# A change to a kernel

A Trainium2 kernel in raw Bass. Each change is traced through the code before it is run; then its result is given, and at the end why.

## The inputs

From the reference program:

~~~python
kernel_name = 'mk_xattn_seq_d2_seqx_r4_7123b8'
~~~

The reference program's inputs, by name, type and shape:

~~~text
x: float32 [8, 112, 512]
ctx_2048: float32 [8, 375, 512]
mask_Bx1xSxS2_ff0: float32 [8, 1, 112, 375]
L0_xattn_Wq: float32 [512, 512]
L0_xattn_bq: float32 [512]
L0_xattn_Wk: float32 [512, 128]
L0_xattn_bk: float32 [128]
L0_xattn_Wv: float32 [512, 128]
L0_xattn_bv: float32 [128]
L0_xattn_Wo: float32 [512, 512]
L0_xattn_bo: float32 [512]
L0_xattn_gamma: float32 [512]
L0_xattn_beta: float32 [512]
L1_xattn_ln1_scale: float32 [512]
L1_xattn_ln1_offset: float32 [512]
L1_xattn_wq1: float32 [512, 2048]
L1_xattn_bq1: float32 [2048]
L1_xattn_wk1: float32 [512, 2048]
L1_xattn_bk1: float32 [2048]
L1_xattn_wv1: float32 [512, 2048]
L1_xattn_bv1: float32 [2048]
L1_xattn_wo1: float32 [2048, 512]
L1_xattn_bo1: float32 [512]
L1_xattn_bias_k1: float32 [1, 1, 16, 128]
L1_xattn_bias_v1: float32 [1, 1, 16, 128]
L1_xattn_ln2_scale: float32 [512]
L1_xattn_ln2_offset: float32 [512]
L1_xattn_wq2: float32 [512, 2048]
L1_xattn_bq2: float32 [2048]
L1_xattn_wk2: float32 [512, 2048]
L1_xattn_bk2: float32 [2048]
L1_xattn_wv2: float32 [512, 2048]
L1_xattn_bv2: float32 [2048]
L1_xattn_wo2: float32 [2048, 512]
L1_xattn_bo2: float32 [512]
L1_xattn_bias_k2: float32 [1, 1, 16, 128]
L1_xattn_bias_v2: float32 [1, 1, 16, 128]
L1_xattn_ln_mlp_scale: float32 [512]
L1_xattn_ln_mlp_offset: float32 [512]
L1_xattn_w_fc1: float32 [512, 2048]
L1_xattn_b_fc1: float32 [2048]
L1_xattn_w_fc2: float32 [2048, 512]
L1_xattn_b_fc2: float32 [512]
~~~

## The kernel

This version passes the check below. Parts that the changes do not touch are left out, as marked.

~~~python
from contextlib import ExitStack
import concourse.bass as bass
from concourse import mybir
F32 = mybir.dt.float32
F32R = mybir.dt.float32r
ALU = mybir.AluOpType
ACT = mybir.ActivationFunctionType
AX_X = mybir.AxisListType.X
P = 128
B, L, S, D = 8, 112, 375, 512
HALVES = 2
HB = B // HALVES
T = HB * L
DC = D // P
SC = 3
KC = S // SC
SK = S + 1
NH0, HD0 = 32, 16
C0 = 4
HPC = NH0 // C0
KV2 = 2
ATT = 2
NH1, HD1 = 16, 128
G1 = 4
HPG = NH1 // G1
GW = HPG * HD1
NG = ATT * G1
MLPG = 4
# ... lines 29 to 32 left out
PJ, SCR, TP = 3, 2, 2
# ... lines 34 to 71 left out
def group_units(a, g):
# ... lines 73 to 79 left out
    for c in range(DC):
        names.append(("r", HB - 1, c))
        if g == G1 - 1 and c % 2 == 1:
            names.append(("x", NORMED_LAST[c // 2]))
    return names + [("v", 1, h) for h in range(HPG)] + [("o", 2), ("o", 3)]
PRE = [places(pre_units(half)) for half in range(HALVES)]
PRE_MID = [places(pre_mids(half)) for half in range(HALVES)]
# ... lines 87 to 93 stand in the diff
PJ_AT, MID_AT = [], []
pj_at, mid_at = 0, 0
for half in range(HALVES):
    at, mid = {"pre": pj_at}, {"pre": mid_at}
    at["l0"], mid["l0"] = at["pre"] + padded(len(PRE[half])), mid["pre"] + len(PRE[half])
    at["w0"], mid["w0"] = at["l0"], mid["l0"]
    pj_at, mid_at = at["w0"] + padded(HB), mid["w0"]
# ... lines 101 to 110 left out
    MID_AT.append(mid)
NT, NQUAD = C0 * HB * HPC, C0 * HB * HPC // 4
SC_A, SC_GU = NT, HB * HPG
SC_H = SC_A + NG * SC_GU
AUX = []
for n in range(NT):
    AUX += [L0_AT[n]] if n in L0_AT else []
# ... lines 118 to 129 stand in the diff
WB_H, WK_H = B_M + MLPG // 2, K_M + MLPG // 2
FREE_K = WK_H - 1
WO_H = 1 + NG + MLPG
# ... lines 133 to 136 left out
RAW_X = RAW_Q + DC
RAW_W0 = RAW_X + DC
RAW_A = RAW_W0 + DC
RAW_GU = 4 * DC
# ... lines 141 to 154 left out
AT_ON = HB * S
AT_OT = AT_ON + P + 1
NAT = 2 * SC * D
NQ = NAT // DC
RH = DC * HPG * L2
V0 = 1 + 2 * HD0
VB = SC * 8 * V0
def xattn_program(nc, x, x_t, ctx_t, mask, wq0, wk0, wv0, wo0, wq, wk, wv, wo, w1, w2,
# ... lines 163 to 166 left out
    q_dram = nc.dram_tensor("queries0_scratch", (HALVES, C0, HPC, 2, 2, HD0, T), F32, kind="Internal").ap()
    rows8_dram = nc.dram_tensor("bias_rows_scratch", (2, NG, GW), F32, kind="Internal").ap()
    nat_dram = nc.dram_tensor("nat_scratch", (B, P, NAT), F32, kind="Internal").ap()
    with ExitStack() as ctx:
        def sb(name, shape, dt=F32):
            return ctx.enter_context(nc.sbuf_tensor(name, shape, dt))
        def sem(name):
            return ctx.enter_context(nc.semaphore(name))
# ... lines 175 to 179 left out
        qo = sb("qo", [P, 2 * HPG, T], F32R)
# ... lines 181 to 197 left out
        ln_cur, neg_max, inv_sum = few[:, 0:8], few[:, 8:16], few[:, 16:24]
# ... lines 199 to 208 left out
        o_t = xacc[0:V0, AT_OT:AT_OT + T]
        o_nat = xacc[:, AT_ON:AT_ON + P].rearrange("p (h d) -> p h d", d=HD0)
# ... lines 211 to 215 left out
        ot0 = [rr[:, i * C0 * T:(i + 1) * C0 * T].rearrange("p (c t) -> p c t", c=C0) for i in range(2)]
        at_pt0 = 2 * C0 * T
        pt0 = [[pt_hi[:], pt_lo[:]],
# ... lines 219 to 221 left out
        q0_split = [rr[:, at_q0 + e * T:at_q0 + (e + 1) * T] for e in range(2)]
        k0_split = [[f[:, 2 * D + e * SK:2 * D + (e + 1) * SK] for e in range(2)] for f in flat["k"]]
        v0 = [t.rearrange("p (s k d) -> p s k d", s=SC, k=8) for t in
              [nat[:, b * VB:(b + 1) * VB] for b in range(HB - 1)] + [k_lo[:].rearrange("p h n -> p (h n)")[:, 0:VB]]]
        wk0_parts = [f[:, 0:D] for f in flat["k"]]
# ... lines 227 to 241 stand in the diff
        raw_ready = [sem("raw_ready0"), sem("raw_ready1")]
        raw_free = [sem("raw_free0"), sem("raw_free1")]
        q_scaled = sem("q_scaled")
        split_hi, raw_scaled = sem("split_hi"), sem("raw_scaled")
        w_ready = {n: sem(f"w{n}_ready") for n in "bko"}
        w_free = {n: sem(f"w{n}_free") for n in "bko"}
        tok_ready, ctx_ready = sem("tok_ready"), sem("ctx_ready")
        ctx_hi_ready = sem("ctx_hi_ready")
        ctx_in = [sem(f"ctx_in{b}") for b in range(HB)]
        ctx_copied = sem("ctx_copied")
        nat_out = [sem("nat_out0"), sem("nat_out1")]
        nat_in = [sem(f"nat_in{c}") for c in range(DC)]
# ... lines 254 to 260 stand in the diff
            sem("ln_chain"), sem("std_ready"), sem("xn_ready"), sem("ln_t"), sem("ln_hi"), sem("ln_par"))
        moments_ready, ln_inv = sem("moments_ready"), sem("ln_inv")
        ln_lo = sem("ln_lo")
        post_ln, bias_added, stats_ready = sem("post_ln"), sem("bias_added"), sem("stats_ready")
        post_inv = sem("post_inv")
        mask_in, bo_in, rows_ready, out_done = sem("mask_in"), sem("bo_in"), sem("rows_ready"), sem("out_done")
        x_in = [sem(f"x_in{b}") for b in range(HB)]
        setup_dma, setup_dve, setup_pool, setup_bv, bx_out = (
            sem("setup_dma"), sem("setup_dve"), sem("setup_pool"), sem("setup_bv"), sem("bx_out"))
        pool_passed, dve_passed, pe_passed, sp_passed, act_passed = (
            sem("pool_passed"), sem("dve_passed"), sem("pe_passed"), sem("sp_passed"), sem("act_passed"))
        first_ctx = [t[:, 0:DC * S].rearrange("p (c n) -> p c n", c=DC) for t in (xacc, probs_flat)]
        came = [[first_ctx[b % 2] for b in range(HB)], [ctx_lo[:, :, b, 0:S].bitcast(F32) for b in range(HB)]]
        rows8 = [t[:].rearrange("p h n -> p (h n)")[0:NG, i * GW:(i + 1) * GW].bitcast(F32)
                 for t, i in ((pt_hi, 0), (pt_hi, 1))]
        row8 = xacc[0:NG, 1536 + SK:1536 + SK + P]
        block = ctx.enter_context(nc.Block())
        @block.sync
        def _(sp):
            sp.dma_start(prm, prm_in).then_inc(setup_dma, 16)
            sp.dma_start(rows8_dram[0], bias_v).then_inc(rows8_in, 16)
            sp.dma_start(rows8_dram[1], bv).then_inc(rows8_in, 16)
            for c in range(C0):
                at = PRM_C + 4 + 3 * ((c - 1) % C0)
                bias0 = prm_in[0:KV2 * 2 * HD0, at:at + 1].rearrange("(k e d) n -> k e d n", k=KV2, e=2)[:, 0, :, :]
# ... lines 286 to 293 left out
            def load_rows(n, w, rows, cols):
                for c in range(DC):
                    load(n + c, w[rows + c * P:rows + (c + 1) * P, cols:cols + GW], (1, GW))
            for hf in range(HALVES):
# ... lines 298 to 302 left out
                def load_q(ag):
                    load_rows(base + RAW_A + ag * RAW_GU + DC, wq, ag // G1 * D, ag % G1 * GW)
# ... lines 305 to 311 left out
                def load_keys0(c, b):
                    if c == 0:
                        sp.wait_ge(k0_out[b % 2], (hf * 2 + b // 2 + 1) * 64)
                    else:
                        sp.wait_ge(sc_ready, hf * SC_H + (c - 1) * HB * HPC + (b + 1) * HPC)
                    sp.sem_inc(sp_passed, 1)
                    sp.dma_start(k_hi[:, b, :].bitcast(F32),
                                 k_dram[hf, b, 2 * c:2 * c + 2].rearrange("g r e d n -> (g r e d) n")).then_inc(k0_in[b], 16)
                def store_queries0(c, split, n):
                    sp.wait_ge(split, n)
# ... lines 322 to 338 stand in the diff
                    return at["pre"] + pre[name] + 1
# ... lines 340 to 342 left out
                load_rows(base, wk0, 0, 0)
                for i in range(2):
                    load(base + RAW_V + i, wv0[2 * i * P:(2 * i + 2) * P, :].rearrange("(c p) n -> p c n", p=P), (2, P))
                if hf == 0:
                    sp.wait_ge(rows8_in, 32)
                    sp.sem_inc(sp_passed, 1)
# ... lines 349 to 358 left out
                for c in range(DC):
                    load(base + RAW_X + c, x_t[c * P:(c + 1) * P, hf * T:(hf + 1) * T], (1, T))
# ... lines 361 to 363 left out
                if hf == 0:
                    store_nat(0, 1, pre_freed("n", 1, SC - 1))
                    store_keys0(1, *pre_split("k", 1))
# ... lines 367 to 374 stand in the diff
                    sp.wait_ge(setup_bv, 3 * HPG)
                    for r, f in enumerate((flat["o"][0], flat["o"][1], flat["o"][0])):
                        sp.dma_start(bx_dram[:, r, :], f[0:NG, :].bitcast(F32)).then_inc(bx_out, 16)
                    store_nat(0, 3, pre_freed("n", 3, SC - 1))
# ... lines 379 to 412 stand in the diff
                        for r, part in enumerate((pt_hi, pt_hi, pt_lo)):
                            sp.dma_start(ex[r * HPG:(r + 1) * HPG, cols].bitcast(F32),
                                         part[KC:KC + 1, :, (SC - 1) * L:SC * L].bitcast(F32)).then_inc(ex_in, 16)
# ... lines 416 to 419 left out
                    sp.sem_inc(sp_passed, 1)
# ... lines 421 to 448 left out
        def _(pool):
# ... lines 450 to 457 left out
            for s in raw_free:
                pool.sem_inc(s, 1)
            def split_free(n, shape, hi, lo, signal, k, done, keep=False, scaled=None):
# ... lines 461 to 465 left out
                pool.sem_inc(pool_passed, 1)
                if scaled is not None:
                    nc.gpsimd.tensor_scalar(src, src, SCALE1, 0.0, ALU.mult, ALU.add).then_inc(q_scaled, 1)
                    pool.wait_ge(q_scaled, scaled)
                nc.gpsimd.tensor_scalar(hi, src, 1.0, 0.0, ALU.mult, ALU.add).then_inc(split_hi, 1)
                pool.wait_ge(split_hi, n + 1)
                nc.gpsimd.tensor_tensor(lo, src, hi.bitcast(F32), ALU.subtract).then_inc(signal, k)
# ... lines 473 to 481 stand in the diff
                for c in range(DC):
                    slot = (n + c) % 2
                    src = raw[:, slot, :].rearrange("p (c r k e d) -> p c r k e d", c=C0, r=2, k=KV2, e=2)[:, :, 0, :, 0, :]
                    hi, lo = (f[:, c * P:(c + 1) * P].rearrange("p (c k d) -> p c k d", c=C0, k=KV2) for f in wk0_parts)
                    pool.wait_ge(raw_ready[slot], ((n + c) // 2 + 1) * 16)
                    nc.gpsimd.tensor_scalar(src, src, SCALE0, 0.0, ALU.mult, ALU.add).then_inc(raw_scaled, 1)
                    pool.wait_ge(raw_scaled, scaled + c + 1)
                    nc.gpsimd.tensor_scalar(hi, src, 1.0, 0.0, ALU.mult, ALU.add).then_inc(split_hi, 1)
                    pool.wait_ge(split_hi, n + c + 1)
                    nc.gpsimd.tensor_tensor(lo, src, hi.bitcast(F32), ALU.subtract).then_inc(w_ready["k"], 1)
                    pool.wait_ge(w_ready["k"], use * DC + c + 1)
                    pool.sem_inc(raw_free[slot], 1)
            def values0(n, use):
                for i in range(2):
                    hi, lo = (f[:, 2 * P * i:2 * P * (i + 1)].rearrange("p (c n) -> p c n", n=P) for f in wv0_parts)
                    split_free(n + i, (2, P), hi, lo, w_ready["k"], 2, use * DC + 2 * (i + 1))
            for hf in range(HALVES):
                base = hf * RAW_H
                use_b, use_k, free_k = hf * WB_H, hf * WK_H, hf * FREE_K
                pool.wait_ge(w_free["k"], free_k + 1)
# ... lines 502 to 506 left out
                for c in range(DC):
                    split_free(base + RAW_X + c, (1, T), h_hi[:, c, :], h_lo[:, c, :], tok_ready, 1, hf * DC + c + 1)
                    if hf == 0 and c == 0:
                        nc.gpsimd.memset(bx[:].bitcast(F32), 0.0)
# ... lines 511 to 524 stand in the diff
                    nc.gpsimd.tensor_tensor(xa[0:L, b, :], xa[0:L, b, :], tmp[0][0:L, :], ALU.add).then_inc(bias_added, 1)
                pool.wait_ge(bias_added, hf * 16 + HB)
                nl = hf * NL
                for b in range(HB):
# ... lines 529 to 531 left out
                    nc.gpsimd.tensor_scalar(tmp[0][0:L, :], xa[0:L, b, :], mean_var[0:L, b, 0:1],
                                            rstd[0:L, b:b + 1], ALU.subtract, ALU.mult).then_inc(xn_ready, 1)
                pool.wait_ge(post_ln, (hf + 1) * 2 * HB)
                for s in raw_free:
                    pool.sem_inc(s, 1)
# ... lines 537 to 543 left out
                for m in range(MLPG):
                    mb = base + RAW_M + m * 2 * DC
                    slot, use = w1_use(hf, m)
# ... lines 547 to 549 left out
        def _(pe):
# ... lines 551 to 555 left out
            def transpose(dst, src, parts):
                return nc.tensor.transpose(dst, src, ident[0:parts, 0:parts])
            def natural(half, b, base, k=1):
                pe.wait_ge(ctx_in[b], half * 16 + 16)
                for s in range(SC):
                    pe.wait_ge(pj_free, base + s + 1)
                    for c in range(DC):
                        last = transpose(pj[(base + s) % PJ][0:KC, c * P:(c + 1) * P],
# ... lines 564 to 593 left out
            for hf in range(HALVES):
                at, pre = PJ_AT[hf], PRE[hf]
                pjb = at["pre"]
                def keys0(b, bank, ready, free, n, chunks=range(DC)):
                    if chunks[0] == 0:
                        if hf == 0:
                            pe.wait_ge(ctx_ready, b + 1)
                        pe.wait_ge(free, n)
                        if b == 0:
                            pe.wait_ge(w_ready["k"], hf * WK_H * DC + DC)
                    for c in chunks:
                        last = three(bank[:, 0:SK], [f[:, c * P:(c + 1) * P] for f in wk0_parts],
                                     (ctx_hi[:, c, b, :], ctx_lo[:, c, b, :]), c == 0, c == DC - 1)
                    if chunks[-1] == DC - 1:
                        last.then_inc(ready, 1)
                def queries0(k, bank, ready, free, n, chunks=range(DC)):
                    if chunks[0] == 0:
                        pe.wait_ge(free, n)
                    for c in chunks:
                        if k == 0:
                            pe.wait_ge(w_ready["b"], hf * WB_H * DC + c + 1)
                            pe.wait_ge(tok_ready, hf * DC + c + 1)
                            pe.sem_inc(pe_passed, 1)
                        last = three(bank[:, 0:T], [w["b"][:, c, k * P:(k + 1) * P] for w in (w_hi, w_lo)],
                                     (h_hi[:, c, :], h_lo[:, c, :]), c == 0, c == DC - 1)
                    if chunks[-1] == DC - 1:
                        last.then_inc(ready, 1)
                def values_t(b):
# ... lines 622 to 627 left out
                    for c in range(DC):
                        last = three(pj[unit % PJ][:, 0:SK], [f[:, c * P:(c + 1) * P] for f in wv0_parts],
                                     (ctx_hi[:, c, b, :], ctx_lo[:, c, b, :]), c == 0, c == DC - 1)
                    last.then_inc(pj_ready, 1)
                def values(b):
# ... lines 633 to 636 left out
                    for s in range(SC):
                        last = transpose(pj[unit % PJ][0:KC, s * P:(s + 1) * P],
                                         vt[:, s * KC:(s + 1) * KC], P)
                    last.then_inc(pj_ready, 1 if b < HB - 1 else 1 + padded(len(pre)) - len(pre))
# ... lines 641 to 644 left out
                for name in pre_units(hf):
# ... lines 646 to 648 left out
                    elif name[0] == "k":
                        keys0(name[1], bank, pj_ready, pj_free, pjb + pre[name] + 1)
                    elif name[0] == "q":
                        queries0(0, bank, pj_ready, pj_free, pjb + pre[name] + 1)
                    elif name[0] == "vt":
# ... lines 654 to 685 stand in the diff
                    if s < SC - 1:
                        nc.tensor.matmul(first_rows, v[:, 0:1 + HD0], p_lo, start=False, stop=False)
# ... lines 688 to 705 stand in the diff
                for n in range(NT):
                    transpose0(n)
# ... lines 708 to 720 stand in the diff
                        weigh0(n // 4 - 1, n % 4 - 1)
                    if n >= 16 and n % 8 == 0:
                        out_transpose0((n - 16) // 8)
                out_transpose0(NT // 8 - 2)
                weigh0(NQUAD - 1, 0)
                weigh0(NQUAD - 1, 1)
                four_transpose0(NQUAD - 2)
# ... lines 728 to 741 stand in the diff
                        unit = gu["k", b, h]
                        pe.wait_ge(pj_free, gpj + unit + 1)
                        for c in range(DC):
                            if b == 0 and h == 0:
                                pe.wait_ge(w_ready["k"], use_k * DC + c + 1)
                            last = three(pj[unit % PJ][:, 0:SK],
                                         [w["k"][:, c, h * P:(h + 1) * P] for w in (w_hi, w_lo)],
                                         (ctx_hi[:, c, b, :], ctx_lo[:, c, b, :]), c == 0, c == DC - 1)
                        last.then_inc(pj_ready, 1)
# ... lines 751 to 757 left out
                    def transpose1(b, h):
# ... lines 759 to 761 left out
                        for s in range(SC):
                            last = transpose(tp[n % TP][0:KC + 1, s * L:(s + 1) * L],
                                             probs[0:L, h, s * KC:(s + 1) * KC + 1], L)
                        last.then_inc(tp_ready, 1)
                    def weigh1(b, c):
# ... lines 767 to 771 left out
                        for s in range(SC):
                            last = three(pj[unit % PJ][:, 0:T],
# ... lines 774 to 869 left out
        def _(act):
            def move(dst, src, ready, n, bias=None, mid=None):
                act.wait_ge(ready, n)
                if bias is None:
                    i = nc.scalar.activation(dst, src, ACT.Copy)
                else:
                    i = nc.scalar.activation(dst, src, ACT.Identity, bias=bias)
                if mid is not None:
                    i.then_inc(mid, 1)
# ... lines 879 to 928 left out
            for hf in range(HALVES):
                at, mid, pre = PJ_AT[hf], MID_AT[hf], PRE[hf]
# ... lines 931 to 946 left out
                def keys0(b, bank, ready, n, mid):
                    if hf * 2 + b // 2 > 0:
                        act.wait_ge(k0_out[b % 2], (hf * 2 + b // 2) * 64)
                    move(k0_split[b % 2][0], bank[:, 0:SK], ready, n, bias=bk0, mid=mid)
                def queries0(c, bank, ready, n, mid):
                    if hf * C0 + c > 0:
                        act.wait_ge(q0_out, (hf * C0 + c) * 64)
                    bias = PRM_C + (0 if c == 0 else 3 * c)
                    move(q0_split[0], bank[:, 0:T], ready, n, bias=prm[:, bias:bias + 1], mid=mid)
                    if c == C0 - 1:
                        act.sem_inc(w_free["b"], 1)
                for name in PRE_MID[hf]:
# ... lines 959 to 961 left out
                    elif name[0] == "k":
                        keys0(name[1], bank, pj_ready, pjb + pre[name] + 1, pj_mid)
                    elif name[0] == "q":
                        queries0(0, bank, pj_ready, pjb + pre[name] + 1, pj_mid)
                    elif name[0] == "vt":
# ... lines 967 to 982 stand in the diff
                for n in range(NT):
                    if n == 4:
                        for t in nat_out:
                            act.wait_ge(t, (hf + 1) * HB // 2 * 16)
                        if hf == 0:
# ... lines 988 to 1003 stand in the diff
                        act.sem_inc(w_free["k"], 1)
                    if n >= 16 and n % 8 == 0:
                        out0((n - 16) // 8)
                    if n == NT - 16:
# ... lines 1008 to 1014 left out
                act.wait_ge(exp_ready, hf * SC_H + SC_A + SCR)
# ... lines 1016 to 1018 left out
                def load_nat(b, c):
                    cols = slice(c * NQ, (c + 1) * NQ)
                    act.dma_start(nat[:, cols].bitcast(F32), nat_dram[hf * HB + b, :, cols]).then_inc(nat_in[c], 16)
                def rows_of(layer):
                    act.dma_start(tmp[2][0:L, :],
                                  rows_in[0:1, (layer + 3) * D:(layer + 4) * D].partition_broadcast(L)).then_inc(rows_ready, 16)
                def attend(a, g):
# ... lines 1026 to 1032 stand in the diff
                        move(k_hi[:, h, 0:S], pj[unit % PJ][:, 0:S], pj_ready, gpj + unit + 1,
                             bias=cur[:, 4 + h:5 + h], mid=pj_mid)
                        if b == HB - 1 and h == HPG - 1:
                            act.sem_inc(w_free["k"], 1)
# ... lines 1037 to 1161 left out
        def _(dve):
            def lo_of(dst, src, hi, mid, n, signal, k=1, bias=None):
                dve.wait_ge(mid, n)
                if bias is None:
                    i = nc.vector.tensor_tensor(dst, src, hi.bitcast(F32), ALU.subtract)
                else:
                    i = nc.vector.scalar_tensor_tensor(dst, src, bias, hi.bitcast(F32), ALU.add, ALU.subtract)
                i.then_inc(signal, k)
# ... lines 1170 to 1185 left out
            def scaled(nl, b, unit, pad=1):
# ... lines 1187 to 1218 left out
            def natural(half, b, base, mid0, k=1):
                for s in range(SC):
                    hi, lo = (stage_parts[b % 2][0:KC, :, e, s, :] for e in range(2))
                    lo_of(lo, pj[(base + s) % PJ][0:KC, :].rearrange("p (c n) -> p c n", c=DC), hi, pj_mid,
                          mid0 + s + 1, pj_free, k if s == SC - 1 else 1)
            def split_ctx(half, b, seen):
                if half == 1:
                    dve.wait_ge(pj_ready, seen)
                lo_of(ctx_lo[:, :, b, 0:S], came[half][b], ctx_hi[:, :, b, 0:S],
                      ctx_hi_ready, half * HB + b + 1, ctx_ready)
            nc.vector.memset(stage[0][96:P, :].bitcast(F32), 0.0)
            dve.wait_ge(setup_pool, 2)
            dve.sem_inc(pj_free, PJ)
# ... lines 1232 to 1238 stand in the diff
            nc.vector.tensor_scalar(bk0, bk0, SCALE0, None, ALU.mult).then_inc(setup_dve, 1)
            q1 = prm[:, 0:PRM_LN].rearrange("p (j e) -> p j e", e=16)[:, :, 0:HPG]
            nc.vector.tensor_scalar(q1, q1, SCALE1, None, ALU.mult).then_inc(setup_dve, 1)
            dve.wait_ge(setup_dve, 2)
            def extra_values():
                dve.wait_ge(setup_pool, 5)
                dve.wait_ge(rows8_in, 64)
                for h in range(HPG):
                    at, cols = h * GW + h * P, slice(h * P, (h + 1) * P)
                    if h > 0:
                        dve.wait_ge(setup_bv, 3 * h)
                    nc.vector.tensor_tensor(row8, rows8[0][:, cols], rows8[1][:, cols], ALU.subtract).then_inc(setup_bv, 1)
# ... lines 1251 to 1255 left out
            for hf in range(HALVES):
                at, mid, pre = PJ_AT[hf], MID_AT[hf], PRE[hf]
# ... lines 1258 to 1265 left out
                def keys0(b, bank, mid, n, free):
                    lo_of(k0_split[b % 2][1], bank[:, 0:SK], k0_split[b % 2][0], mid, n, free, bias=bk0)
                def queries0(c, bank, mid, n, free):
                    bias = PRM_C + (0 if c == 0 else 3 * c)
                    lo_of(q0_split[1], bank[:, 0:T], q0_split[0], mid, n, free, bias=prm[:, bias:bias + 1])
                def values_out(b):
                    hi, lo = (v0[b][0:KC, :, :, 1 + e * HD0:1 + (e + 1) * HD0] for e in range(2))
# ... lines 1273 to 1282 left out
                for name in pre_units(hf):
# ... lines 1284 to 1288 left out
                    elif name[0] == "q":
                        queries0(0, bank, pj_mid, midb + PRE_MID[hf][name] + 1, pj_free)
                    elif name[0] == "vt":
                        values_t_out(name[1])
                    elif name[0] == "v":
                        if hf == 0 and name[1] == 0:
                            empty_rows()
# ... lines 1296 to 1302 stand in the diff
                        probs[0:L, n % 4, 0:S], scores[n % SCR][0:L, 0:S], mask_v[:, n // HPC % HB, :], -1.0, 3.0e38,
# ... lines 1304 to 1325 stand in the diff
                    max0(n)
# ... lines 1327 to 1348 stand in the diff
                    dve.wait_ge(cur_ready, hf * CUR_H + ag + 1)
                    kb = cur[:, 8:12].unsqueeze(2)
                    nc.vector.tensor_copy(k_hi[:, :, S:SK], kb).then_inc(kbias_hi, 1)
                    dve.wait_ge(kbias_hi, hf * NG + ag + 1)
# ... lines 1353 to 1355 left out
                def attend(a, g):
                    ag = hf * NG + a * G1 + g
                    gpj, gmid = at["g", a, g], mid["g", a, g]
                    gu, gm = GU[a][g], GM[a][g]
                    nl = hf * NL + a
# ... lines 1361 to 1367 stand in the diff
                        lo_of(k_lo[:, h, 0:S], pj[gu[name] % PJ][:, 0:S], k_hi[:, h, 0:S], pj_mid,
                              gmid + gm[name] + 1, pj_free, bias=cur[:, 4 + h:5 + h])
                    def queries1(h):
                        name = ("q", h)
                        lo_of(qo_lo[:, h, :], pj[gu[name] % PJ][:, 0:T], qo_hi[:, h, :], pj_mid,
                              gmid + gm[name] + 1, pj_free, bias=cur[:, h:h + 1])
                    def max1(b, h):
                        n = b * HPG + h
                        dve.wait_ge(sc_ready, gsc + n + 1)
# ... lines 1377 to 1391 left out
                    def weigh1(b, c):
                        name, cols = ("r", b, c), slice(b % 2 * L, b % 2 * L + L)
# ... lines 1394 to 1396 left out
                    def values1(two, h):
                        name, cols = ("v", two, h), slice(two * L2, (two + 1) * L2)
# ... lines 1399 to 1517 left out
                    def keys1(h):
                        name = ("k", 0, h)
                        lo_of(k_lo[:, h, 0:S], pj[gu[name] % PJ][:, 0:S], k_hi[:, h, 0:S], pj_mid,
                              mid["g", 0, 0] + GM[0][0][name] + 1, pj_free, bias=cur[:, 4 + h:5 + h])
# ... lines 1522 to 1628 left out
~~~

## The check

Each version is built for the chip and then run in the instruction-level simulator with its race detector on. The run must end, and the outputs must be finite and agree with the reference within bounds. A version can fail by a data race, a semaphore race, a deadlock, NaN or inf, wrong values, a read of memory that it has not written, or a refusal by the build. The simulator fills memory that was never written with NaN and refuses most reads of bytes that still belong to an earlier tile. The race detector takes semaphore waits and drains, with what follows from them, as order. Queue order serves between TensorE's matmuls and transposes, except in the row-tile case below; on another engine it does not order a compute instruction's write after an earlier compute instruction's read, whatever the distance. It also counts as data races, when nothing orders them, two engines on one PSUM bank and 32-partition quadrant, reads included; two matmuls from different row tiles of one tiling mode into one bank and quadrant; and two Pool instructions in which different Q7 cores both read or both write the same 16 partitions, the cores being counted from each operand's start partition. A wait on an engine's compute instruction covers its earlier compute instructions. Most reads of SBUF or PSUM bytes last written under another tensor's name are refused, padding included.

## Change 1, to the kernel above

~~~diff
--- before.py
+++ after.py
@@ -87,7 +87,7 @@
 GU = [[places(group_units(a, g)) for g in range(G1)] for a in range(ATT)]
 GM = [[places([n for n in group_units(a, g) if n[0] not in "ox"]) for g in range(G1)] for a in range(ATT)]
 MID_GU = len(GM[0][0])
-L0_AT = {1: ("k", 2), 9: ("k", 3), 15: ("q", 1), 47: ("q", 2), 79: ("q", 3)}
+L0_AT = {1: ("k", 2), 5: ("k", 3), 12: ("q", 1), 44: ("q", 2), 76: ("q", 3)}
 MLP_U = [HPG + HB + SC, HPG + HB]
 MLP_O = [HPG + SC, HPG]
 MLP_PAD = [padded(n) - n for n in MLP_U]
@@ -118,12 +118,15 @@
     AUX += [("four", (n - 10) // 4)] if n >= 10 and n % 4 == 2 else []
     AUX += [("batch", (n - 16) // 8)] if n >= 16 and n % 8 == 0 else []
 AUX += [("batch", NT // 8 - 2), ("four", NQUAD - 2), ("four", NQUAD - 1), ("batch", NT // 8 - 1)]
-NAUX = 2
 AUX_UNIT = places(AUX)
 AUX_MID = places([name for name in AUX if name[0] != "four"])
 AUX_H, AUX_MID_H = len(AUX), len(AUX_MID)
-TP_A = TM_A = NT
-TP_H = TM_H = NT + NG * SC_GU
+def aux_before(name):
+    i = AUX_UNIT[name]
+    same = [j for j in range(i) if name[0] in "kq" or AUX[j][0] in "kq"
+            or AUX[j][0] == name[0] and (AUX[j][1] - name[1]) % 2 == 0]
+    return same[-1] + 1 if same else 0
+TP_H = TM_H = NG * SC_GU
 O_H = NQUAD
 B_G, K_G = 1, 2
 B_M, K_M = B_G + 2 * NG, K_G + NG
@@ -227,15 +230,19 @@
         wv0_parts = [f[:, D:2 * D] for f in flat["k"]]
         stage = [rr[:, i * NAT:(i + 1) * NAT] for i in range(2)]
         stage_parts = [t.rearrange("p (c e s n) -> p c e s n", c=DC, e=2, s=SC) for t in stage]
-        pj = [ctx.enter_context(nc.psum_tensor(f"pj{i}", [P, 512], F32)) for i in range(PJ)]
+        pj_two = ctx.enter_context(nc.psum_tensor("pj_two", [P, 2, 512], F32))
+        pj2 = ctx.enter_context(nc.psum_tensor("pj2", [P, 512], F32))
+        pj = [pj_two[:, 0, :], pj_two[:, 1, :], pj2[:, :]]
         scores = [ctx.enter_context(nc.psum_tensor(f"scores{i}", [P, 512], F32)) for i in range(SCR)]
-        tp = [ctx.enter_context(nc.psum_tensor(f"tp{i}", [P, 512], F32)) for i in range(TP)]
+        tp_two = ctx.enter_context(nc.psum_tensor("tp_two", [P, 2, 512], F32))
+        tp = [tp_two[:, i, :] for i in range(TP)]
         o_ps = ctx.enter_context(nc.psum_tensor("o_ps", [P, 512], F32))
-        o_banks, aux = (o_ps, pj[PJ - 1]), pj[0:NAUX]
+        twos, aux = (tp_two, pj_two), pj2
         pj_ready, pj_mid, pj_free = sem("pj_ready"), sem("pj_mid"), sem("pj_free")
         sc_ready = sem("sc_ready")
         tp_ready, tp_mid, tp_free = sem("tp_ready"), sem("tp_mid"), sem("tp_free")
         o_ready, o_mid = sem("o_ready"), sem("o_mid")
+        two_ready, two_mid, two_free = sem("two_ready"), sem("two_mid"), sem("two_free")
         aux_ready, aux_mid, aux_free = sem("aux_ready"), sem("aux_mid"), sem("aux_free")
         max_ready, exp_ready = sem("max_ready"), sem("exp_ready")
         inv_ready, norm_ready = sem("inv_ready"), sem("norm_ready")
@@ -254,7 +261,7 @@
         ex_in, bx_in, rows8_in = sem("ex_in"), sem("bx_in"), sem("rows8_in")
         cur_ready, kbias_hi = sem("cur_ready"), sem("kbias_hi")
         k0_out, q0_out = [sem("k0_out0"), sem("k0_out1")], sem("q0_out")
-        k0_in, q0_in = [sem(f"k0_in{b}") for b in range(HB)], [sem(f"q0_in{kv}") for kv in range(KV2)]
+        k0_in, q0_in = [sem(f"k0_in{b}") for b in range(HB)], [sem(f"q0_in{b}") for b in range(HB)]
         o_inv, o_nat_ready = sem("o_inv"), sem("o_nat_ready")
         qh_done = sem("qh_done")
         ln_chain, std_ready, xn_ready, ln_t, ln_hi, ln_par = (
@@ -274,6 +281,11 @@
         rows8 = [t[:].rearrange("p h n -> p (h n)")[0:NG, i * GW:(i + 1) * GW].bitcast(F32)
                  for t, i in ((pt_hi, 0), (pt_hi, 1))]
         row8 = xacc[0:NG, 1536 + SK:1536 + SK + P]
+        def four_out(u):
+            return aux[0:L, 4 * V0 * (u % 2):4 * V0 * (u % 2 + 1)].rearrange("p (h x) -> p h x", x=V0)
+        def batch_out(i):
+            at = 8 * V0 + i % 2 * L
+            return aux[:, at:at + L]
         block = ctx.enter_context(nc.Block())
         @block.sync
         def _(sp):
@@ -322,17 +334,20 @@
                     for r in range(2):
                         for e in range(2):
                             sp.dma_start(q_dram[hf, c, :, r, e, :, :], q0_split[e].bitcast(F32)).then_inc(q0_out, 16)
-                def load_queries0(c, kv):
-                    sp.wait_ge(q0_out, (hf * C0 + c + 1) * 64)
+                def load_queries0(c, b):
+                    if b == 0:
+                        sp.wait_ge(q0_out, (hf * C0 + c + 1) * 64)
                     if c > 0:
-                        sp.wait_ge(sc_ready, hf * SC_H + c * HB * HPC - 4 * (KV2 - 1 - kv))
-                    sp.sem_inc(sp_passed, 1)
-                    sp.dma_start(qo[64 * kv:64 * kv + 64, 4 * kv:4 * kv + 4, :].bitcast(F32),
-                                 q_dram[hf, c, 4 * kv:4 * kv + 4].rearrange("j r e d t -> (r e d) j t")).then_inc(q0_in[kv], 16)
+                        sp.wait_ge(sc_ready, hf * SC_H + (c - 1) * HB * HPC + (b + 1) * HPC)
+                    cols = slice(b * L, (b + 1) * L)
+                    for kv in range(KV2):
+                        sp.dma_start(qo[64 * kv:64 * kv + 64, 4 * kv:4 * kv + 4, cols].bitcast(F32),
+                                     q_dram[hf, c, 4 * kv:4 * kv + 4, :, :, :, cols].rearrange("j r e d t -> (r e d) j t")
+                                     ).then_inc(q0_in[b], 16)
                 def pre_split(*name):
                     return pj_free, at["pre"] + pre[name] + 1 + PJ
                 def aux_split(*name):
-                    return aux_free, hf * AUX_H + AUX_UNIT[name] + 1 + NAUX
+                    return aux_free, hf * AUX_H + AUX_UNIT[name] + 1
                 def load_row(n, w, c):
                     load(n + c, w[c * P:(c + 1) * P, 0:GW], (1, GW))
                 def pre_freed(*name):
@@ -367,8 +382,8 @@
                     load_keys0(0, 0)
                     load_keys0(0, 1)
                     store_queries0(0, *pre_split("q", 0))
-                    load_queries0(0, 0)
-                    load_queries0(0, 1)
+                    for b in range(HB):
+                        load_queries0(0, b)
                     sp.wait_ge(pj_free, pre_freed("n", 2, SC - 1) + PJ)
                     load_mask()
                     store_nat(0, 2, pre_freed("n", 2, SC - 1))
@@ -379,34 +394,30 @@
                 else:
                     store_queries0(0, *pre_split("q", 0))
                     load_keys0(0, 0)
-                    load_queries0(0, 0)
-                    load_queries0(0, 1)
+                    for b in range(HB):
+                        load_queries0(0, b)
                     store_keys0(1, *pre_split("k", 1))
                     load_keys0(0, 1)
                 for b in (2, 3):
                     store_keys0(b, *aux_split("k", b))
                     load_keys0(0, b)
-                    load_keys0(1, b - 2)
                 for c in range(1, C0):
                     store_queries0(c, *aux_split("q", c))
-                    load_keys0(c, 2)
-                    load_queries0(c, 0)
-                    load_keys0(c, 3)
-                    load_queries0(c, 1)
+                    for b in range(HB):
+                        load_keys0(c, b)
+                        load_queries0(c, b)
+                        if c == 3 and b == 1:
+                            load_q(0)
                     if c == 1:
+                        load_rows(base + RAW_W0, wo0, 0, 0)
                         if hf == 0:
                             sp.dma_start(ctx_dram, ctx_t[:, HB:B, :]).then_inc(ctx_copied, 16)
-                        load_rows(base + RAW_W0, wo0, 0, 0)
                     elif c == 2:
                         load_k(0)
-                    if c + 1 < C0:
-                        load_keys0(c + 1, 0)
-                        load_keys0(c + 1, 1)
-                load_q(0)
                 for ag in range(NG):
                     a, g = divmod(ag, G1)
                     gpj, unit = at["g", a, g], GU[a][g]
-                    gtp = hf * TP_H + TP_A + ag * SC_GU
+                    gtp = hf * TP_H + ag * SC_GU
                     def store_extra(b):
                         sp.wait_ge(tp_free, gtp + b * HPG + HPG + TP)
                         cols = slice(b % 2 * L, b % 2 * L + L)
@@ -473,9 +484,16 @@
                 pool.wait_ge(signal, done)
                 if not keep:
                     pool.sem_inc(raw_free[slot], 1)
-            def weights(n, name, free, use, keep=0, scaled=None):
-                pool.wait_ge(w_free[name], free + 1)
-                for c in range(DC):
+            def scale_outputs(hf, i):
+                pool.wait_ge(o_inv, hf * O_H + 2 * i + 2)
+                pool.wait_ge(aux_free, hf * AUX_H + AUX_UNIT["four", 2 * i + 1] + 1)
+                nc.gpsimd.tensor_tensor(o_nat[0:L], o_nat[0:L],
+                                        inv_sum[0:L, :].unsqueeze(2).broadcast_to([L, HPC, HD0]),
+                                        ALU.mult).then_inc(o_nat_ready, 1)
+            def weights(n, name, free, use, keep=0, scaled=None, chunks=range(DC)):
+                if chunks[0] == 0:
+                    pool.wait_ge(w_free[name], free + 1)
+                for c in chunks:
                     split_free(n + c, (1, GW), w_hi[name][:, c, :], w_lo[name][:, c, :], w_ready[name], 1,
                                use * DC + c + 1, c >= DC - keep, None if scaled is None else scaled + c + 1)
             def keys0(n, use, scaled):
@@ -511,14 +529,19 @@
                         nc.gpsimd.memset(ex[:].bitcast(F32), 0.0)
                         for f in flat["o"]:
                             nc.gpsimd.memset(f[0:NG, :].bitcast(F32), 0.0).then_inc(setup_pool, 1)
-                weights(base + RAW_W0, "o", hf * WO_H, hf * WO_H)
-                def queries1(ag, keep=0):
+                def queries1(ag, keep=0, chunks=range(DC)):
                     weights(base + RAW_A + ag * RAW_GU + DC, "b", use_b + B_G + 2 * ag, use_b + B_G + 2 * ag, keep,
-                            (hf * NG + ag) * DC)
-                def keys1(ag):
-                    weights(base + RAW_A + ag * RAW_GU, "k", free_k + 1 + ag, use_k + K_G + ag)
-                keys1(0)
-                queries1(0, keep=2)
+                            (hf * NG + ag) * DC, chunks=chunks)
+                def keys1(ag, chunks=range(DC)):
+                    weights(base + RAW_A + ag * RAW_GU, "k", free_k + 1 + ag, use_k + K_G + ag, chunks=chunks)
+                for i in range(NT // 8):
+                    scale_outputs(hf, i)
+                    if i in (3, 4):
+                        weights(base + RAW_W0, "o", hf * WO_H, hf * WO_H, chunks=range(2 * i - 6, 2 * i - 4))
+                    if i in (7, 8):
+                        keys1(0, range(2 * i - 14, 2 * i - 12))
+                    if i in (9, 10):
+                        queries1(0, keep=2, chunks=range(2 * i - 18, 2 * i - 16))
                 pool.wait_ge(bo_in, hf * 16 + 16)
                 for b in range(HB):
                     pool.wait_ge(x_in[b], hf * 16 + 16)
@@ -654,32 +677,34 @@
                         values_t(name[1])
                     elif name[0] == "v":
                         values(name[1])
-                sc0, tp0, o0, aux0 = hf * SC_H, hf * TP_H, hf * O_H, hf * AUX_H
+                sc0, two0, o0, aux0 = hf * SC_H, hf * NT // 2, hf * O_H, hf * AUX_H
                 def scores0(n):
                     c, b, j = n // (HB * HPC), n // HPC % HB, n % HPC
                     if n % HPC == 0:
                         pe.wait_ge(k0_in[b], (hf * C0 + c + 1) * 16)
-                    if b == 0 and j % 4 == 0:
-                        pe.wait_ge(q0_in[j // 4], (hf * C0 + c + 1) * 16)
+                        pe.wait_ge(q0_in[b], (hf * C0 + c + 1) * 32)
                     pe.wait_ge(max_ready, sc0 + n + 1)
                     nc.tensor.matmul(scores[n % SCR][0:L, 0:SK], qo[:, j, b * L:(b + 1) * L],
                                      k_hi[:, b, :], start=True, stop=True).then_inc(sc_ready, 1)
                 def transpose0(n):
+                    two, i = divmod(n, 2)
                     pe.wait_ge(exp_ready, sc0 + n + 1 + SCR)
-                    pe.wait_ge(tp_free, tp0 + n + 1)
+                    if i == 0 and two >= 2:
+                        pe.wait_ge(two_free, two0 + two - 1)
                     for s in range(SC):
-                        last = transpose(tp[n % TP][0:KC, s * L:(s + 1) * L],
+                        last = transpose(twos[two % 2][0:KC, i, s * L:(s + 1) * L],
                                          probs[0:L, n % 4, s * KC:(s + 1) * KC], L)
-                    last.then_inc(tp_ready, 1)
+                    if i == 1:
+                        last.then_inc(two_ready, 1)
                 def weigh0(u, s):
                     c, b, kv = u // (2 * HB), u // 2 % HB, u % 2
                     if s == 0:
-                        pe.wait_ge(tp_free, tp0 + 4 * u + 4 + TP)
-                        if u > 1:
-                            pe.wait_ge(o_mid, o0 + u - 1)
+                        pe.wait_ge(two_free, two0 + 2 * u + 2)
+                        if u > 0:
+                            pe.wait_ge(o_mid, o0 + u)
                     v = v0[b][0:KC, s, 2 * c + kv, :]
                     p_hi, p_lo = (t[0:KC, :, s * L:(s + 1) * L] for t in pt0[u % 2])
-                    all_rows, first_rows = (o_banks[u % 2][0:m, 0:T] for m in (V0, 1 + HD0))
+                    all_rows, first_rows = (o_ps[0:m, 0:T] for m in (V0, 1 + HD0))
                     if s == SC - 1:
                         nc.tensor.matmul(first_rows, v[:, 0:1 + HD0], p_lo, start=False, stop=False)
                     last = nc.tensor.matmul(all_rows, v, p_hi, start=(s == 0), stop=(s == SC - 1))
@@ -688,18 +713,15 @@
                     if s == SC - 1:
                         last.then_inc(o_ready, 1)
                 def four_transpose0(u):
-                    unit = AUX_UNIT["four", u]
                     pe.wait_ge(o_mid, o0 + u + 1)
-                    pe.wait_ge(aux_free, aux0 + unit + 1)
+                    pe.wait_ge(aux_free, aux0 + aux_before(("four", u)))
                     for h in range(4):
-                        last = transpose(aux[unit % NAUX][0:L, V0 * h:V0 * h + V0], o_t[:, h * L:(h + 1) * L], V0)
+                        last = transpose(four_out(u)[:, h, :], o_t[:, h * L:(h + 1) * L], V0)
                     last.then_inc(aux_ready, 1)
                 def out_transpose0(i):
-                    unit = AUX_UNIT["batch", i]
                     pe.wait_ge(o_nat_ready, hf * C0 * HB + i + 1)
-                    pe.wait_ge(aux_free, aux0 + unit + 1)
-                    transpose(aux[unit % NAUX][:, 0:L],
-                              o_nat[0:L, :, :].rearrange("p h d -> p (h d)"), L).then_inc(aux_ready, 1)
+                    pe.wait_ge(aux_free, aux0 + aux_before(("batch", i)))
+                    transpose(batch_out(i), o_nat[0:L, :, :].rearrange("p h d -> p (h d)"), L).then_inc(aux_ready, 1)
                 pe.wait_ge(pj_free, at["l0"] + PJ)
                 for n in range(4):
                     scores0(n)
@@ -708,13 +730,10 @@
                     if n + 4 < NT:
                         scores0(n + 4)
                     for step, name in L0_AT.items():
-                        unit = AUX_UNIT[name]
-                        place = name[1], aux[unit % NAUX], aux_ready, aux_free, aux0 + unit + 1
-                        if name[0] == "k" and n in (step - 1, step):
+                        if n in (step - 1, step):
                             i = 2 * (n - step + 1)
-                            keys0(*place, (i, i + 1))
-                        if name[0] == "q" and step - 4 < n <= step:
-                            queries0(*place, (n - step + 3,))
+                            make = keys0 if name[0] == "k" else queries0
+                            make(name[1], aux, aux_ready, aux_free, aux0 + aux_before(name), (i, i + 1))
                     if n >= 10 and n % 4 == 2:
                         four_transpose0((n - 10) // 4)
                     if n >= 5 and n % 4 >= 1:
@@ -728,14 +747,15 @@
                 weigh0(NQUAD - 1, 2)
                 four_transpose0(NQUAD - 1)
                 out_transpose0(NT // 8 - 1)
-                pe.wait_ge(aux_free, aux0 + AUX_H + NAUX)
+                pe.wait_ge(aux_free, aux0 + AUX_H)
+                pe.wait_ge(two_free, two0 + NT // 2)
                 for b in range(HB):
                     out_part(at["w0"], hf * WO_H, b, b, ot0, pad=3 if b == HB - 1 else 1)
                 def attend(a, g):
                     ag = hf * NG + a * G1 + g
                     gpj, gu = at["g", a, g], GU[a][g]
                     gsc = hf * SC_H + SC_A + (a * G1 + g) * SC_GU
-                    gtp = hf * TP_H + TP_A + (a * G1 + g) * SC_GU
+                    gtp = hf * TP_H + (a * G1 + g) * SC_GU
                     use_q = hf * WB_H + B_G + 2 * (a * G1 + g)
                     use_k, use_o = hf * WK_H + K_G + a * G1 + g, hf * WO_H + 1 + a * G1 + g
                     def keys1(b, h):
@@ -967,16 +987,16 @@
                         values_t(name[1])
                     elif name[0] == "v":
                         values(name[1])
-                sc0, tp0, o0, aux0 = hf * SC_H, hf * TP_H, hf * O_H, hf * AUX_H
+                sc0, two0, o0, aux0 = hf * SC_H, hf * NT // 2, hf * O_H, hf * AUX_H
                 def exps0(n):
                     act.wait_ge(max_ready, sc0 + n + 1 + SCR)
                     nc.scalar.activation(probs[0:L, n % 4, 0:S], probs[0:L, n % 4, 0:S], ACT.Exp,
                                          bias=neg_max[0:L, n % HPC:n % HPC + 1], scale=-1.0).then_inc(exp_ready, 1)
                 def outputs(u):
-                    move(o_t, o_banks[u % 2][0:V0, 0:T], o_ready, o0 + u + 1, mid=o_mid)
+                    move(o_t, o_ps[0:V0, 0:T], o_ready, o0 + u + 1, mid=o_mid)
                 def out0(i):
                     unit, (c, b) = AUX_UNIT["batch", i], divmod(i, HB)
-                    move(ot0[0][:, c, b * L:(b + 1) * L], aux[unit % NAUX][:, 0:L], aux_ready, aux0 + unit + 1,
+                    move(ot0[0][:, c, b * L:(b + 1) * L], batch_out(i), aux_ready, aux0 + unit + 1,
                          bias=prm[:, PRM_C + 2 + 3 * c:PRM_C + 3 + 3 * c], mid=aux_mid)
                 for n in range(3):
                     exps0(n)
@@ -988,16 +1008,18 @@
                             act.wait_ge(bx_out, 48)
                             act.sem_inc(w_free["o"], 1)
                         act.sem_inc(act_passed, 1)
-                    move(pt0[n // 4 % 2][0][0:KC, n % 4, :], tp[n % TP][0:KC, 0:SC * L], tp_ready,
-                         tp0 + n + 1, mid=tp_mid)
+                    if n >= 8 and n % 4 == 0:
+                        outputs((n - 8) // 4)
+                    if n % 2 == 1:
+                        two = n // 2
+                        move(pt0[n // 4 % 2][0][0:KC, n % 4 - 1:n % 4 + 1, :], twos[two % 2][0:KC, :, 0:SC * L],
+                             two_ready, two0 + two + 1, mid=two_mid)
                     if n + 3 < NT:
                         exps0(n + 3)
-                    if n >= 8 and n % 4 == 0:
-                        outputs((n - 8) // 4)
                     if n in L0_AT:
                         name, unit = L0_AT[n], AUX_UNIT[L0_AT[n]]
                         make = keys0 if name[0] == "k" else queries0
-                        make(name[1], aux[unit % NAUX], aux_ready, aux0 + unit + 1, aux_mid)
+                        make(name[1], aux, aux_ready, aux0 + unit + 1, aux_mid)
                     if n == 20:
                         for t in k0_out:
                             act.wait_ge(t, (hf + 1) * 2 * 64)
@@ -1026,7 +1048,7 @@
                     ag = hf * NG + a * G1 + g
                     gpj, gmid, gu = at["g", a, g], mid["g", a, g], GU[a][g]
                     gsc = hf * SC_H + SC_A + (a * G1 + g) * SC_GU
-                    gtp = hf * TP_H + TP_A + (a * G1 + g) * SC_GU
+                    gtp = hf * TP_H + (a * G1 + g) * SC_GU
                     nl = hf * NL + a
                     def keys1(b, h):
                         unit = gu["k", b, h]
@@ -1232,7 +1254,6 @@
             dve.sem_inc(max_ready, SCR)
             dve.sem_inc(exp_ready, SCR)
             dve.sem_inc(tp_free, TP)
-            dve.sem_inc(aux_free, NAUX)
             dve.sem_inc(ex_in, 16)
             nc.vector.memset(stage[1][96:P, :].bitcast(F32), 0.0)
             dve.wait_ge(setup_dma, 80)
@@ -1296,7 +1317,7 @@
                         if hf == 0 and name[1] == 2:
                             extra_values()
                         values_out(name[1])
-                sc0, tm0, aux0, am0 = hf * SC_H, hf * TM_H, hf * AUX_H, hf * AUX_MID_H
+                sc0, two0, aux0, am0 = hf * SC_H, hf * NT // 2, hf * AUX_H, hf * AUX_MID_H
                 def max0(n):
                     dve.wait_ge(sc_ready, sc0 + n + 1)
                     nc.vector.tensor_tensor_reduce(
@@ -1304,22 +1325,16 @@
                         ALU.add, ALU.min, neg_max[0:L, n % HPC:n % HPC + 1]).then_inc(max_ready, 1)
                 def sum_outputs(u):
                     unit, at_h = AUX_UNIT["four", u], 4 * (u % 2)
-                    four = aux[unit % NAUX][0:L, 0:4 * V0].rearrange("p (h x) -> p h x", x=V0)
+                    four = four_out(u)
                     dve.wait_ge(aux_ready, aux0 + unit + 1)
                     nc.vector.reciprocal(inv_sum[0:L, at_h:at_h + 4], four[:, :, 0]).then_inc(o_inv, 1)
                     nc.vector.tensor_reduce(o_nat[0:L, at_h:at_h + 4, :],
                                             four[:, :, 1:V0].rearrange("p h (e d) -> p h d e", e=2),
                                             AX_X, ALU.add).then_inc(aux_free, 1)
-                def scale_outputs(i):
-                    dve.wait_ge(o_inv, hf * O_H + 2 * i + 2)
-                    dve.wait_ge(aux_free, aux0 + AUX_UNIT["four", 2 * i + 1] + 1 + NAUX)
-                    nc.vector.tensor_tensor(o_nat[0:L], o_nat[0:L],
-                                            inv_sum[0:L, :].unsqueeze(2).broadcast_to([L, HPC, HD0]),
-                                            ALU.mult).then_inc(o_nat_ready, 1)
                 def out0(i):
                     name, (c, b) = ("batch", i), divmod(i, HB)
                     hi, lo = (o[:, c, b * L:(b + 1) * L] for o in ot0)
-                    lo_of(lo, aux[AUX_UNIT[name] % NAUX][:, 0:L], hi, aux_mid, am0 + AUX_MID[name] + 1, aux_free,
+                    lo_of(lo, batch_out(i), hi, aux_mid, am0 + AUX_MID[name] + 1, aux_free,
                           bias=prm[:, PRM_C + 2 + 3 * c:PRM_C + 3 + 3 * c])
                 dve.wait_ge(mask_in, hf * 16 + 16)
                 for n in range(4):
@@ -1327,22 +1342,21 @@
                 for n in range(NT):
                     if n + 4 < NT:
                         max0(n + 4)
-                    lo_of(pt0[n // 4 % 2][1][0:KC, n % 4, :], tp[n % TP][0:KC, 0:SC * L],
-                          pt0[n // 4 % 2][0][0:KC, n % 4, :], tp_mid, tm0 + n + 1, tp_free)
+                    if n % 2 == 1:
+                        two = n // 2
+                        hi, lo = (p[0:KC, n % 4 - 1:n % 4 + 1, :] for p in pt0[n // 4 % 2])
+                        lo_of(lo, twos[two % 2][0:KC, :, 0:SC * L], hi, two_mid, two0 + two + 1, two_free)
                     if n in L0_AT:
                         name = L0_AT[n]
                         make = keys0 if name[0] == "k" else queries0
-                        make(name[1], aux[AUX_UNIT[name] % NAUX], aux_mid, am0 + AUX_MID[name] + 1, aux_free)
+                        make(name[1], aux, aux_mid, am0 + AUX_MID[name] + 1, aux_free)
                     if n >= 10 and n % 4 == 2:
                         sum_outputs((n - 10) // 4)
-                        if n % 8 == 6:
-                            scale_outputs((n - 14) // 8)
                     if n >= 16 and n % 8 == 0:
                         out0((n - 16) // 8)
                 out0(NT // 8 - 2)
                 sum_outputs(NQUAD - 2)
                 sum_outputs(NQUAD - 1)
-                scale_outputs(NT // 8 - 1)
                 out0(NT // 8 - 1)
                 def group_operands(ag):
                     nc.vector.tensor_copy(cur[:], prm[:, ag * 16:(ag + 1) * 16]).then_inc(cur_ready, 1)
@@ -1361,7 +1375,7 @@
                     rows = hf * 64 + (a + 2) * 16
                     st = hf * ST_H + 2 * HB + (a * G1 + g) * HB
                     gsc = hf * SC_H + SC_A + (a * G1 + g) * SC_GU
-                    gtm = hf * TM_H + TM_A + (a * G1 + g) * SC_GU
+                    gtm = hf * TM_H + (a * G1 + g) * SC_GU
                     gg = ag * SC_GU
                     def keys1(b, h):
                         name = ("k", b, h)
~~~

### Trace

1. The hunks in order.
 - `L0_AT` steps move to 1, 5, 12, 44, 76.
 - `NAUX` goes; `aux_before` arrives; `TP_H` drops its NT part.
 - PSUM: `pj_two` (2 banks), `pj2`, two scores, `tp_two` (2 banks), `o_ps`. `aux` becomes `pj2`; `twos` is (tp_two, pj_two). Semaphores `two_ready/mid/free` are new.
 - `q0_in` is per b. `four_out` and `batch_out` divide the aux bank.
 - SP: `load_queries0(c, b)` and its order; `load_q(0)` moves inside c=3, b=1.
 - Pool: `scale_outputs` moves from DVE; weights take `chunks`.
 - PE, ACT and DVE: layer 0 loops run on pairs.

2. Space. PSUM holds 2+1+2+2+1 = 8 banks, exactly the eight of the Trainium skill's PSUM page. The aux bank: V0 = 33, `four_out` spans 0:132 and 132:264, `batch_out` starts at 264 and 376 and ends at 488, under 512. The k and q units use 0:376 and 0:448, so they overlap everything there.

3. AUX order. Within one n the list is L0, four, batch. n=1 k2 (0), 5 k3 (1), 10 four0 (2), 12 q1 (3), 14 four1 (4), 16 batch0 (5), 18 four2 (6), 22 four3 (7), 24 batch1 (8), 26 four4 (9). PE at n=12 issues q1 chunks in n=11 and n=12, after four0 at n=10. `aux_before(q1)` = 3, so all earlier units are freed. four1: same = q1, giving 4. four2 (6): last same is q1 (3) or four0 (2), giving 4. four3: four1 (4), giving 5. batch1: q1, giving 4; four4: four2 (6), giving 7.

4. Can `aux_free` reach a count by another unit's free? All frees are DVE increments in AUX order: k3 at n=5, four0 at 10, q1 at 12, four1 at 14, batch0 at 16. DVE increments are in order, so the count names the unit.

5. Bank conflict in aux. four2 on PE needs only `aux_free` ≥ aux0+4, though batch0 (5) and four1 (4) are possibly still being read. `four_transpose0(2)` runs at n=18 and writes `four_out(0)` on partitions 0:112 of bank pj2. DVE `sum_outputs(1)` reads `four_out(1)` of that same bank and quadrants; its free gives count 5. Does anything else order them? four2 waits `o_mid` ≥ o0+3. ACT `outputs(2)` comes at ACT n=16, after ACT's move at n=15, whose `two_ready` needs PE transposes. What holds ACT behind DVE's `sum_outputs(1)` at DVE n=14?

6. ACT `outputs(2)` needs `o_ready` 3, from weigh0(2,2). weigh0(2,0) waits `two_free` ≥ 6, the DVE `lo_of` at n=11. That precedes DVE's n=14 work. ACT n=15 runs exps0 up to 17 before `outputs(2)` at n=16; exps0(17) waits `max_ready` ≥ 18+SCR, issued by DVE as max0(17) at n=13, also before sum 1. exps0(18) follows `outputs(2)`.

7. PE's own waits before n=18: scores0(21) at n=17 waits `max_ready` ≥ 22, which with the initial SCR=2 means max0 for n'=19 done, issued at DVE n=15. DVE's n=15 follows sum_outputs(1) at n=14. At PE n=18, scores0(22) stands before four_transpose0(2) and waits 23, max0(20), issued at DVE n=16. A wait on an engine's compute instruction covers its earlier compute instructions, so four1's read is complete. The question closes for this pair.

8. Generally, at PE step n every DVE step through n-3 is finished, plus max0(n+2) at the head of DVE n-2. DVE `sum_outputs` for four(n) is at DVE n. So PE four at n (n%4=2) against batch at n-2: DVE out0 at n-2 comes after max0(n+2) within that step. PE n=18: scores0(22) waits for max0(20) (DVE n=16), and out0(0) reads batch0 at the end of DVE n=16. That read is not covered. Other orders: four2 waits only aux ≥ 4 (batch0's free is 6) and `o_mid` 3.

9. More waits of PE at n=18. `transpose0(18)` precedes or follows the scores in the left-out loop head; printed order is `transpose0(n)`, then scores0(n+4). It waits `exp_ready` for 18: exps0(18) is issued by ACT at n=15, and transpose0 18 is i=0, two=9, waiting `two_free` ≥ 8, i.e. `lo_of` of pair 7 at DVE n=15. Those are before DVE n=16's out0(0). ACT's read of batch0 is `out0(0)` at ACT n=16, placed after `outputs(2)`, exps0(19) and others. `o_mid` ≥ 3 covers only `outputs(2)`, at the head of ACT n=16. PE n=17's `transpose0(17)` needs exps0(17), issued at ACT n=14; PE n=18 needs exps0(18), at ACT n=15.

10. So PE may issue four_transpose0(2) at n=18, writing bank pj2 partitions 0:112, while ACT out0(0) reads `batch_out(0)` (partitions 0:128) and DVE out0(0) reads it. PE's only relevant waits are satisfied by events before both. Could weigh0 at n=17 or 18 help? At n=17, n%4=1: weigh0(3,0) waits `two_free` ≥ 8 and `o_mid` ≥ 3, where pair 7's `lo_of` is at DVE n=15. No help. The columns are disjoint (0:132 against 264:376), but the check counts two engines on one bank and quadrant, and the skill's PSUM page says to guard by bank × quadrant, not address.

11. Is ACT's read ordered before by data? PE batch0 is written at n=16 after `o_nat_ready`, from Pool; nothing in PE n=17 or 18 waits for `aux_mid`. scores0(22)'s max0(20) needs sc 21, not ACT's out0. The path stays open.

12. The converse, PE batch0 at n=16 against DVE four1 reading: scale_outputs on Pool waits `aux_free` for four1, so it is ordered. PE batch1 at n=24 waits for four3 likewise. The exposed direction is four after batch, recurring every 8 steps.

13. Remaining places. `sp_passed` is dropped in `load_queries0`, where c>0 overwrites qo columns b after all scores of c-1, b, and `sc_ready` orders that. `q0_in[b]` totals 32 per c, with the next increment after its scores. `o_ps` is reused after `o_mid` ≥ u. pj_two first use at pair 1 follows `pj_free` at l0+PJ. `aux_free` starts at 0, and `aux_split` n+1 fits. For c≥1, load_keys0 at b waits for sc of c-1, which PE reaches independently. Pool `scale_outputs(3)` precedes wo0 chunks; raw slots feed load_rows on SP. load_k(0) rows wait for `raw_free` after wo0's four chunks, at i=4; SP is then at c=2, before c=3's loads, and PE needs c=3 only at n=92, i=4 finishing near 40. q loads likewise: two free after k chunks at i=7 and 8, near n=72, so no cycle shows.

14. Forecast: the four-after-batch write into bank pj2 at PE n=18 beside ACT and DVE reads of `batch_out(0)` has no ordering wait, so the race detector should report a PSUM bank conflict first. The left-out PE line between steps is the remaining uncertainty, though the printed waits of that loop do not cover it.

Verdict before the run: it fails with a data race (chance of passing: 21 in 100).

### Result

The version failed with a data race.

~~~text
PsumBankConflict: PSUM bank conflict (core 0): PE WRITE(pj2) and the earlier Activation READ(pj2) both use PSUM bank 2, partitions 0-31, and nothing orders them: the earlier instruction is Activation instruction #67 and engine PE is only synchronized with Activation instructions through #65.
Prior Instruction I-21655 : ACT Activation wait:S[aux_ready]>=6 out=[dt.float32r@rr_set:[[7168, 128], [1, 112]]] in=[dt.float32@pj2_set+264:[[512, 128], [1, 112]], dt.float32@prm_set+170:[[264, 128], [1, 1]], 1, 0] func=ActivationFunctionType.Identity  update:S[aux_mid]++1
Current Instruction I-4701 :  PE Matmult wait:S[aux_free]>=4 out=[dt.float32@pj2_set:[[512, 112], [1, 33]]] in=[dt.float32@ident_set:[[128, 33], [1, 33]], dt.float32@xacc_set+1629:[[2077, 33], [1, 112]]] start_tensor_calc=True stop_tensor_calc=True is_transpose=True tile_size=(64, 128) tile_position=(0, 0) 
~~~

## Trying a fix

Step 10 found it: `out0(0)`, waiting `aux_ready` 6, is the Activation read at pj2+264; `four_transpose0(2)`, waiting only `aux_free` 4, is the PE write. `aux_before` filters by kind and parity, but the bank is shared. All earlier units must be freed, for every aux write.

~~~diff
--- before.py
+++ after.py
@@ -123,8 +123,5 @@
 AUX_H, AUX_MID_H = len(AUX), len(AUX_MID)
 def aux_before(name):
-    i = AUX_UNIT[name]
-    same = [j for j in range(i) if name[0] in "kq" or AUX[j][0] in "kq"
-            or AUX[j][0] == name[0] and (AUX[j][1] - name[1]) % 2 == 0]
-    return same[-1] + 1 if same else 0
+    return AUX_UNIT[name]
 TP_H = TM_H = NG * SC_GU
 O_H = NQUAD
~~~

`four_transpose0(2)` now waits for count 6, given by DVE `out0(0)` after ACT's `aux_mid`, so both reads are over; every aux unit is serialized alike. In the loop the freeing work needs only earlier PE steps. The new risk is a deadlock in the tail: `four_transpose0(NQUAD - 2)` needs the batch before it freed, and ACT's order there is left out, likely `out0` before the last `outputs`. Faults further on may also have been hidden. Chance of passing: 73 in 100.

The patched version passed the check.

The pass confirms that waiting for every earlier free closes both the Activation and the DVE read; the patched version was not run on a chip. It cures the fault. It gives up writing a "four" while a batch is still read, so the column split in `four_out` and `batch_out` now buys no overlap. The forecast guessed ACT's left-out tail order; the run shows only that it does not block.

## Why change 1 failed

The deciding rule, in the stated check and in the Trainium skill's PSUM page, is bank × 32-partition quadrant, disjoint columns included. Before the change, neighbouring units of `AUX` alternated between two banks, and each waited for the free of the unit two earlier. That page measured wrong reads and `PSUM_COLLISION` on trn2, so a chip is exposed whenever the accesses overlap; no chip run of this version is shown.

The trace in hindsight. The forecast was right. Steps 3, 9 and 10 decided it; the DVE pair in step 10 is not printed by the message.

Step 6 is false: "exps0(18) follows `outputs(2)`". It is issued at ACT n=15 through `exps0(n + 3)`, before `outputs(2)` at n=16, as step 9 says. Its "exps0 up to 17" is off by one for the same reason.

Steps 9 and 14 speak of left-out lines in the PE loop. The lines of that loop are all printed, between the listing and the diff, with `transpose0(n)` before `scores0(n + 4)`, so that uncertainty did not exist.

Step 2 overstates that the k and q units "overlap everything there": a k unit uses 0:376 and `batch_out(1)` starts at 376, so those two only share the bank. In `AUX` both k units come before any batch, so the forecast does not depend on it.

Step 13 has "i=4 finishing near 40" and "near n=72": `scale_outputs(4)` needs four9 at n=46, `scale_outputs(8)` needs four17 at n=78. Step 13 also stops too early on the slots: with two raw slots, the last two of the four rows for `keys1(0)` need the frees of its first two chunks, at i=7 (four15, n=70), and the last two rows for `queries1(0)` need those at i=9 (four19, n=86). Its raw-slot reasoning rests on the left-out `load` body; the patched version keeps that order and passes, which settles the deadlock doubt in the simulator.

To carry over. When a change packs several units into one PSUM bank by column and relaxes the free waits to units with overlapping columns, check every pair of units by bank and quadrant: the write must still be ordered, by its own wait or by what follows from other waits, after every earlier read by another engine in the same bank and quadrant.
